# A change to a kernel

A Trainium2 kernel in raw Bass. Each change is traced through the code before it is run; then its result is given, and at the end why.

## The inputs

From the reference program:

~~~python
kernel_name = 'mk_adj_ffn_d1_adj_r2_495cfe'
_drawn_inputs = setup_inputs
def setup_inputs(seed: int=0):
    np.random.seed(seed)
    _w = jnp.asarray
    def _rec_inputs():
        import jax
        import jax.numpy as jnp
        _gk = jax.random.key(seed)
        x = 4.136e-05 + 0.9999 * jax.random.normal(jax.random.fold_in(_gk, 1), (2048, 256), jnp.float32)
        _a = jax.random.bernoulli(jax.random.fold_in(_gk, 2), 0.00195312, (2048, 2048))
        _a = jnp.logical_or(_a, jnp.swapaxes(_a, -1, -2))
        _af = _a.astype(jnp.float32)
        adj = _af
        return (x, adj)
    x, adj = _rec_inputs()
    def _L0_gnn_setup():
        import jax, jax.numpy as jnp
        import numpy as np
        N = 8192
        D_IN = 256
        D_OUT = 256
        AVG_DEG = 32.0
        key = jax.random.key(seed)
        k1, k2, k3, k4 = jax.random.split(key, 4)
        p = AVG_DEG / N
        adjacency = (jax.random.uniform(k1, (N, N)) < p).astype(jnp.float32)
        adjacency = jnp.maximum(adjacency, adjacency.T)
        node_degree = jnp.sum(adjacency, axis=1, keepdims=True) + 1.0
        x = jax.random.normal(k2, (N, D_IN), dtype=jnp.float32)
        W = jax.random.normal(k3, (D_IN, D_OUT), dtype=jnp.float32) * (1.0 / np.sqrt(D_IN))
        b = jax.random.normal(k4, (D_OUT,), dtype=jnp.float32) * 0.01
        return {'x': x, 'adjacency': adjacency, 'node_degree': node_degree, 'W': W, 'b': b}
    _L0_gnn_all = _L0_gnn_setup()
    _L0_gnn_in = {k: v for k, v in _L0_gnn_all.items() if k in ('W', 'b')}
    del _L0_gnn_all
    def _L0_ffn_setup():
        import jax, jax.numpy as jnp
        import numpy as np
        E = 8
        K = 1
        D = 256
        I = 1024
        B, T = (2, 1024)
        key = jax.random.key(seed)
        ks = jax.random.split(key, 7)
        s = 0.02
        x = jax.random.normal(ks[0], (B, T, D), jnp.float32)
        gate_w = jax.random.normal(ks[1], (E, D), jnp.float32) * s
        w1 = jax.random.normal(ks[2], (E, I, D), jnp.float32) * s
        w2 = jax.random.normal(ks[3], (E, D, I), jnp.float32) * s
        w3 = jax.random.normal(ks[4], (E, I, D), jnp.float32) * s
        sw1 = jax.random.normal(ks[5], (I, D), jnp.float32) * s
        sw2 = jax.random.normal(ks[6], (D, I), jnp.float32) * s
        return {'x': x, 'gate_w': gate_w, 'w1': w1, 'w2': w2, 'w3': w3, 'sw1': sw1, 'sw2': sw2}
    _L0_ffn_all = _L0_ffn_setup()
    _L0_ffn_in = {k: v for k, v in _L0_ffn_all.items() if k in ('gate_w', 'w1', 'w2', 'w3', 'sw1', 'sw2')}
    del _L0_ffn_all
    return {'x': x, 'adj': adj, 'L0_gnn_W': _L0_gnn_in['W'], 'L0_gnn_b': _L0_gnn_in['b'], 'L0_ffn_gate_w': _L0_ffn_in['gate_w'], 'L0_ffn_w1': _L0_ffn_in['w1'], 'L0_ffn_w2': _L0_ffn_in['w2'], 'L0_ffn_w3': _L0_ffn_in['w3'], 'L0_ffn_sw1': _L0_ffn_in['sw1'], 'L0_ffn_sw2': _L0_ffn_in['sw2']}
def setup_inputs(seed=0):
    import zlib
    import numpy as np
    out = dict(_drawn_inputs(seed))
    spreads = {}
    factors = {'L0_gnn_b': 8.0}
    for name, (base, spread) in spreads.items():
        noise = np.random.default_rng([zlib.crc32(name.encode()), seed]).standard_normal(out[name].shape)
        drawn = base * np.exp(spread * noise) if base else spread * noise
        out[name] = jnp.asarray(drawn.astype(out[name].dtype))
    for name, factor in factors.items():
        out[name] = (out[name] * factor).astype(out[name].dtype)
    return out
~~~

## The kernel

This version passes the check below. Parts that the changes do not touch are left out, as marked.

~~~python
# ... lines 1 to 4 stand in the diff
F32R = mybir.dt.float32r
BF16 = mybir.dt.bfloat16
I32 = mybir.dt.int32
U32 = mybir.dt.uint32
ALU = mybir.AluOpType
ACT = mybir.ActivationFunctionType
AX_X = mybir.AxisListType.X
P = 128
BANK = 512
EPS = 1e-5
def gnn_moe(nc, x_in, adj_t, w_in, b_in, gate_t, experts, sw1_t, sw2_t, out):
    N, D = out.shape
    E = gate_t.shape[1]
    I = sw1_t.shape[1]
    NT = N // P
    KD = D // P
    NI = I // P
    QT = BANK // P
    NQ = NT // QT
    CJ = 2
    NC = NT // CJ
    RAW = 4
    TURN = NT - 4
    AR = 4
    HALF = 2 * P
    NB = 2 * NQ * NI
    STEPS = NT + E - 1
# ... lines 32 to 48 left out
    def place(name, shape, dtype, at=None):
        n = size[dtype]
        for k in shape[1:]:
            n *= k
        n = (n + 31) // 32 * 32
        where = top if at is None else at
        t = nc.alloc_sbuf_tensor_at(name, shape, dtype, offset=where[0])
        where[0] += n
        assert where[0] <= nc.sbuf_usable_end, (name, where[0])
        return t
    resid = place("resid", [P, NT, D], F32)
    y_at = [top[0]]
    rows = place("rows", [P, NT, ROW], F32)
    norm = rows[:, :, 0:D]
    xfT_hi = place("xfT_hi", [P, 2, KD, BANK], F32R)
    xfT_lo = place("xfT_lo", [P, 2, KD, BANK], F32R)
    y_rows = place("y_rows", [P, STEPS, D], F32, y_at)
    assert y_at[0] <= top[0]
    gel = place("gel", [P, 2, HALF], F32)
    gel_hi = place("gel_hi", [P, 2, HALF], F32R)
    gel_lo = place("gel_lo", [P, 2, HALF], F32R)
    xs = place("xs", [P, XR, ROW], F32)
    pad_row = place("pad_row", [P, ROW], F32)
    xsT_hi = place("xsT_hi", [P, KD, P], F32R)
    xsT_lo = place("xsT_lo", [P, KD, P], F32R)
    ident = place("ident", [P, P], F32)
    ident_r = place("ident_r", [P, P], F32R)
    ones = place("ones", [P, P], BF16)
    before = place("before", [P, P], BF16)
    gate_r = place("gate_r", [P, KD, 2 * E], F32R)
    gate_out = place("gate_out", [P, BANK], F32)
    gate_raw = place("gate_raw", [P, KD, E], F32)
    e_less = place("e_less", [P, NT, E], F32)
    k128 = place("k128", [P, E, NT], F32)
    s_iota = place("s_iota", [P, STEPS, E], F32)
    upto = place("upto", [P, E, E], F32)
    eps = place("eps", [P, 1], F32)
    stats = place("stats", [P, QT, 6], F32)
# ... lines 87 to 92 stand in the diff
    logit = place("logit", [P, NT, E], F32)
    top1 = place("top1", [P, QT], F32)
    choice = place("choice", [P, QT], F32)
    hot = place("hot", [P, QT, E], F32)
    hot_b = place("hot_b", [P, NT, E], BF16)
    r_a = place("r_a", [P, QT, E], F32)
    rank_base = place("rank_base", [P, E], F32)
    first_row = place("first_row", [P, E], F32)
    counts = place("counts", [P, E], F32)
    gap = place("gap", [P, E], F32)
    weight = place("weight", [P, 3, QT], F32)
    tiles = place("tiles", [P, E], F32)
    ends = place("ends", [P, E], F32)
    r_e = place("r_e", [P, E, NT], F32)
    r_s = place("r_s", [P, STEPS, E], F32)
    pos_f = place("pos_f", [P, QT], F32)
    fill_row = place("fill_row", [P, E], I32)
    step_row = place("step_row", [P, STEPS], I32)
    step_at = place("step_at", [P, STEPS], F32)
    pos = place("pos", [P, NT], U32)
    step_f = place("step_f", [P, STEPS], F32)
    step_chunks = place("step_chunks", [P, STEPS], I32)
    step_i = place("step_i", [P, STEPS], I32)
    step_slot = place("step_slot", [P, STEPS], I32)
    end_i = place("end_i", [P, E], I32)
    table_use = place("table_use", [P, 1], F32)
    row_token = place("row_token", [P, STEPS], U32)
    sw_at = [top[0]]
    sw1_hi = place("sw1_hi", [P, KD, I], F32R)
    sw1_lo = place("sw1_lo", [P, KD, I], F32R)
    sw2_r = place("sw2_r", [P, NI, 2, D], F32R)
    sil = place("sil", [P, I], F32, sw_at)
    hid = place("hid", [P, I], F32, sw_at)
    hidT_hi = place("hidT_hi", [P, NI, P], F32R, sw_at)
    hidT_lo = place("hidT_lo", [P, NI, P], F32R, sw_at)
    eraw_more = place("eraw_more", [P, EC - ER, ECW], F32, sw_at)
    assert sw_at[0] <= top[0]
    eraw = place("eraw", [P, ER, ECW], F32)
    front = [top[0]]
    ering = place("ering", [P, 2, 2, WCOL], F32R)
    zz = place("zz", [P, NT, 2, D], F32R, front)
    araw = place("araw", [P, RAW, CJ, BANK], F32, front)
    a_hi = place("a_hi", [P, AR, BANK], F32R, front)
    a_lo = place("a_lo", [P, AR, BANK], F32R, front)
    sw1_raw = place("sw1_raw", [P, KD, I], F32, front)
    sw2_raw = place("sw2_raw", [P, NI, D], F32, front)
    w_raw = place("w_raw", [P, KD, D], F32, front)
    w_hi = place("w_hi", [P, KD, D], F32R, front)
    w_lo = place("w_lo", [P, KD, D], F32R, front)
    bias = place("bias", [P, D], F32, front)
    agg_at = [front[0]]
    xnT_hi = place("xnT_hi", [P, 2, KD, P], F32R, front)
    xnT_lo = place("xnT_lo", [P, 2, KD, P], F32R, front)
    agg = place("agg", [P, QT, D], F32, agg_at)
# ... lines 147 to 154 stand in the diff
    STORE_FROM = 3 * EC + ER
    with ExitStack() as ctx:
        bank = [ctx.enter_context(nc.psum_tensor(f"bank{i}", [P, BANK], F32)) for i in range(8)]
        def acc(q, it):
            return bank[(4 if q % 2 else 0) + it]
        def other(q):
            return 0 if q % 2 else 4
        def xf_bank(q, b):
            return bank[other(q + 1) + b]
        def gate_bank(q):
            return bank[4 if q == NQ - 1 else other(q + 1) + 2]
        def logit_in(q):
            return bank[(4, 0, 7, 5)[q]][:, 0:QT * 2 * E]
        def rank_in(q, first, n):
            at = QT * 2 * E + first
            return bank[(4, 0, 7, 5)[q]][:, at:at + n]
        def degree_in(q):
            return bank[other(q) + (3 if q > 0 else 1)][:, 0:QT]
        def up_bank(m):
            stage = min(m // (2 * NI), NQ - 2)
            return bank[(4 if m >= (2 * NQ - 1) * NI else other(stage + 1)) + m % 2]
        def shared_bank(hq, k):
            if hq % 2:
                return acc(min(hq // 2 + 1, NQ - 1), 2 + k)
            return bank[other(min(hq // 2, NQ - 2) + 1) + 2 + k]
        def sem(name):
            return ctx.enter_context(nc.semaphore(name))
# ... lines 182 to 190 left out
        dve_consts = sem("dve_consts")
# ... lines 192 to 196 left out
        var_ready = sem("var_ready")
# ... lines 198 to 206 left out
        z_copied = sem("z_copied")
        bias_added = sem("bias_added")
        adj_hi_ok = sem("adj_hi_ok")
        adj_lo_ok = sem("adj_lo_ok")
        adj_counted = sem("adj_counted")
        agg_tile = sem("agg_tile")
        agg_sum = sem("agg_sum")
        deg_ps = sem("deg_ps")
        dinv_ok = sem("dinv_ok")
        agg_copied = sem("agg_copied")
        agg_free = sem("agg_free")
        xfT_ps = sem("xfT_ps")
        xfT_hi_ok = sem("xfT_hi_ok")
        xfT_lo_ok = sem("xfT_lo_ok")
        gate_ps = sem("gate_ps")
        gate_copied = sem("gate_copied")
        logit_ps = sem("logit_ps")
        logit_ok = sem("logit_ok")
        sh_ps = sem("sh_ps")
        sh_gelu = sem("sh_gelu")
        sh_hi = sem("sh_hi")
        sh_lo = sem("sh_lo")
        sh_used = sem("sh_used")
        sh_free = sem("sh_free")
        hot_ok = sem("hot_ok")
        rank_ps = sem("rank_ps")
# ... lines 233 to 239 stand in the diff
        filled = sem("filled")
        ehi_first = [sem(f"ehi_first{h}") for h in range(3)]
        ehi_loaded = [sem(f"ehi_loaded{h}") for h in range(3)]
        eraw_loaded = [sem(f"eraw_loaded{s}") for s in range(EC)]
        elo_ok = sem("elo_ok")
        xs_loaded = [sem(f"xs_loaded{s}") for s in range(XR)]
        xsT_ps = sem("xsT_ps")
        xsT_hi_ok = sem("xsT_hi_ok")
        xsT_lo_ok = sem("xsT_lo_ok")
        up_ps = sem("up_ps")
        silu_ok = sem("silu_ok")
        hid_ok = sem("hid_ok")
        hidT_ps = sem("hidT_ps")
        hidT_hi_ok = sem("hidT_hi_ok")
        hidT_lo_ok = sem("hidT_lo_ok")
        steps_done = sem("steps_done")
        y_copied = sem("y_copied")
        y_ok = sem("y_ok")
        token_ok = sem("token_ok")
        x2_stored = sem("x2_stored")
        out_stored = sem("out_stored")
        def two_tiles(xfT, q, b):
            return xfT[:, q % 2, :, b * HALF:(b + 1) * HALF].rearrange("p k (t n) -> p t k n", t=2)
        def raw_at(e, c):
            slot = c % ER if isinstance(e, int) and e < 2 else c
            return slot, eraw[:, slot, :] if slot < ER else eraw_more[:, slot - ER, :]
# ... lines 266 to 284 left out
        def _(sp):
            def rows_of_x(first, last, loaded):
                sp.dma_start(resid[:, first:last, :], x_in[:, first:last, :]).then_inc(loaded, 16)
# ... lines 288 to 304 left out
            def rows_of_out(first, last):
                sp.dma_start(out[first * P:last * P, :].rearrange("(t p) d -> p t d", p=P), resid[:, first:last, :]
# ... lines 307 to 340 left out
        def _(pool):
# ... lines 342 to 370 left out
            def adj_lows(q, first, last):
                for j in range(first, last):
# ... lines 373 to 402 left out
                    h = EP.index(c * ECW)
                    if first:
                        pool.wait_ge(ehi_first[h], 16)
                    else:
                        pool.wait_ge(ehi_loaded[h], e * 16)
                raw_slot, raw = raw_at(e, c)
                pool.wait_ge(eraw_loaded[raw_slot], raws_loaded(e, c))
                pool.tensor_tensor(ering[:, slot, 1, c * ECW:(c + 1) * ECW], raw,
                                   ering[:, slot, 0, c * ECW:(c + 1) * ECW].bitcast(F32),
                                   ALU.subtract).then_inc(elo_ok, 1)
            def expert(e, slot, last=None, ahead=None, next_at=EC - 3):
                for c in range(EC):
                    static = isinstance(e, int)
                    if c == EC // 4 and last is not None:
                        pool.wait_ge(steps_done, last)
                        if static:
                            low(e, slot, c)
                        expert_high(e, slot, 2)
                        if static:
                            continue
                    if c == next_at and ahead is not None:
                        pool.wait_ge(xsT_ps, ahead)
                        if static:
                            low(e, slot, c)
                        expert_high(e + 1, 1 - slot, 0)
                        expert_high(e + 1, 1 - slot, 1)
# ... lines 429 to 434 stand in the diff
                    pool.indirect_dma_start(out=sorted_x,
                                            out_offset=bass.IndirectOffsetOnAxis(ap=pos[:, t:t + 1], axis=0),
                                            in_=rows[:, t, :], in_offset=None).then_inc(scattered, 16)
            first_lows()
            adj_lows(1, 0, AR)
            for q in range(1, NQ):
                adj_lows(q, AR, NT)
                if q >= 2:
# ... lines 443 to 448 stand in the diff
            shared_lows(LAST, 2)
            pool.wait_ge(agg_sum, NQ)
            pool.wait_ge(adj_counted, NQ * NT)
# ... lines 452 to 463 stand in the diff
                shared_lows(LAST + 18 + 2 * i, 2)
            pool.wait_ge(elo_ok, MORE)
            for c in range(MORE, EC):
                low(0, 0, c, True)
            pool.wait_ge(routed, 1)
            expert(1, 1, ahead=end_of(0), next_at=EC - 1)
            with pool.Fori(1, E // 2 - 1) as pair:
                for u in range(2):
                    expert(pair * 2 + u, u, end_of(pair * 2 + (u - 2)), ahead=end_of(pair * 2 + (u - 1)))
            expert(E - 2, 0, end_of(E - 4), ahead=end_of(E - 3))
            expert(E - 1, 1, end_of(E - 3))
            pool.wait_ge(x2_stored, 16 * (1 + NT // 2))
            for s in range(STEPS):
                pool.wait_ge(token_ok, s + 1)
                pool.wait_ge(y_ok, s + 1)
                pool.indirect_dma_start(out=out, out_offset=bass.IndirectOffsetOnAxis(ap=row_token[:, s:s + 1], axis=0),
                                        in_=y_rows[:, s, :], in_offset=None, bounds_check=NT * P - 1,
                                        oob_is_err=False, compute_op=ALU.add).then_inc(out_stored, 16)
        @block.scalar
        def _(act):
            act.dma_start(w_raw[:], w_in.rearrange("(k p) n -> p k n", p=P)).then_inc(w_loaded, 16)
            def load_table(function):
                act.activation(table_use[:], eps[:], function)
            def stds(k, first=0, last=QT):
                act.wait_ge(var_ready, QT * k + last)
                act.activation(std[:, first:last], mv[:, first:last, 1], ACT.Sqrt, bias=eps[:, 0:1]
                               ).then_inc(std_ready, 1)
            def scaled_rows(t, k):
                act.wait_ge(scale_ready, k)
                act.activation(norm[:, t, :], resid[:, t, :], ACT.Identity, bias=shift[:, t % QT:t % QT + 1],
                               scale=rstd[:, t % QT:t % QT + 1]).then_inc(ln_ready, 1)
# ... lines 495 to 510 left out
            act.wait_ge(dve_consts, 1)
            load_table(ACT.Sqrt)
            stds(0, 0, 1)
# ... lines 514 to 518 left out
            stds(0, 1, QT)
            act.wait_ge(consts, 1)
            act.activation(ident_r[:], ident[:], ACT.Copy).then_inc(split_hi, 1)
            xn_high(1)
            LATER = (6, 9)
            for t in range(NT):
                z_high(t)
                if t != 2 and t + 2 < NT:
                    xn_high(4 if t == 3 else t + 2)
                if t % QT == 1 and 1 < t // QT + 1 < NQ:
                    stds(t // QT + 1)
                adj_high(t % (RAW * CJ), t // (RAW * CJ) + 1, t - AR + 1 if t >= AR else None)
                if t == 1:
                    stds(1)
                if t == 3:
                    xn_high(5)
                if QT <= t + 3 < NT:
                    scaled_rows(t + 3, (t + 3) // QT)
                if t == LATER[0]:
                    act.dma_start(gate_raw[:], gate_t.rearrange("(k p) n -> p k n", p=P)).then_inc(gate_loaded, 16)
                    act.dma_start(sw1_raw[:], sw1_t.rearrange("(k p) n -> p k n", p=P)).then_inc(shared_loaded, 16)
                elif t == LATER[1]:
                    act.dma_start(sw2_raw[:], sw2_t.rearrange("(k p) n -> p k n", p=P)).then_inc(shared_loaded, 16)
            def adj_highs(q, first, last):
                for j in range(first, last):
                    n = q * NT + j
                    adj_high(n % (RAW * CJ), n // (RAW * CJ) + 1, n - AR + 1)
            def copy_sums(q):
# ... lines 547 to 555 stand in the diff
                    act.activation(two_tiles(xfT_hi, q, b),
                                   xf_bank(q, b)[:, :].rearrange("p (t k n) -> p t k n", t=2, k=KD),
                                   ACT.Copy).then_inc(xfT_hi_ok, 1)
            def shared_blocks(first, n):
                def one(u, m, early):
                    act.wait_ge(sh_ps, m + 1)
                    if not early:
                        act.wait_ge(sh_lo, m - 1)
                    act.activation(gel[:, u, :], up_bank(first + u)[:, 0:HALF], ACT.Gelu).then_inc(sh_gelu, 1)
                    act.wait_ge(sh_gelu, m + 1)
                    if not early:
                        act.wait_ge(sh_used, m - 1)
                    act.activation(gel_hi[:, u, :], gel[:, u, :], ACT.Copy).then_inc(sh_hi, 1)
                skip = 2 if first == 0 else 0
                for m in range(skip):
                    one(m, m, True)
                if n - skip == 2:
                    for u in range(2):
                        one(u, first + skip + u, False)
                else:
                    with act.Fori(0, (n - skip) // 2) as m:
                        for u in range(2):
                            one(u, m * 2 + (first + skip + u), False)
            def split_gate():
                act.wait_ge(gate_loaded, 16)
                act.activation(gate_r[:, :, 0:E], gate_raw[:], ACT.Copy).then_inc(split_hi, 1)
# ... lines 582 to 584 left out
                    act.wait_ge(agg_free, QT)
                if i >= 4:
                    act.wait_ge(sw_lo_ok, i - (3 if i < 6 else 1))
                raw = shared_piece(i, sw1_raw, sw2_raw)
                act.activation(piece_bank(i), raw, ACT.Copy)
                act.activation(shared_piece(i, sw1_hi, sw2_r[:, :, 0, :]), raw, ACT.Copy).then_inc(sw_hi_ok, 1)
            adj_highs(1, 0, AR)
            copy_sums(0)
            for q in range(1, NQ):
                if q == 1:
                    split_gate()
                for j in range(AR, NT - 1):
                    adj_highs(q, j, j + 1)
                    if q == 1 and AR + 2 <= j < AR + 10:
                        shared_piece_high(j - AR - 2)
                    if j == AR + 3:
                        stds(NQ + q - 1)
                    if AR + 4 <= j < AR + 6:
                        for i in range(2):
                            scaled_rows((q - 1) * QT + 2 * (j - AR - 4) + i, NQ + q - 1)
                xfT_highs(q - 1)
                adj_highs(q, TURN + AR - 1, NT)
                load_table(ACT.Gelu)
                copy_sums(q)
                if q == 1:
                    act.wait_ge(consts, 2)
# ... lines 611 to 628 stand in the diff
                act.dma_start(xs[:, u, :], sorted_x[bass.ds(row, P), :]).then_inc(xs_loaded[u], 16)
            def rows_high(n):
                act.wait_ge(xsT_ps, n)
                act.activation(xsT_hi[:], xsT_in(n - 1).rearrange("p (k n) -> p k n", k=KD), ACT.Copy
                               ).then_inc(xsT_hi_ok, 1)
            def silus(s):
                for h in range(IH):
                    act.wait_ge(up_ps, s * IH + (h + 1))
                    act.activation(sil[:, h * BANK:(h + 1) * BANK], bank[h][:, :], ACT.Silu).then_inc(silu_ok, 1)
            def y_copy(s):
                act.wait_ge(steps_done, s + 2)
                act.activation(y_rows[:, bass.ds(s, 1), :].rearrange("p a d -> p (a d)"), bank[6][:, 0:D],
                               ACT.Copy).then_inc(y_copied, 1)
            def hid_highs(s):
                for h in range(IH):
                    act.wait_ge(hidT_ps, s * IH + (h + 1))
                    act.activation(hidT_hi[:, h * 4:(h + 1) * 4, :],
                                   bank[4 + h][:, :].rearrange("p (k n) -> p k n", n=P), ACT.Copy
                                   ).then_inc(hidT_hi_ok, 1)
            def step(s, u):
                if not isinstance(s, int) or s + 2 < STEPS:
                    act.wait_ge(hid_ok, (s - 1) * IH)
                    load_rows(s + 2, (u + 2) % XR)
                silus(s)
                if not isinstance(s, int) or s + 1 < STEPS:
                    rows_high(s + 2)
                y_copy(s - 1)
                hid_highs(s)
            act.wait_ge(routed, 1)
            rows_high(1)
            shared_blocks(NB - 2, 2)
            load_table(ACT.Silu)
            silus(0)
            rows_high(2)
            hid_highs(0)
            with act.Fori(0, (STEPS - 3) // XR) as i:
                for u in range(XR):
                    step(i * XR + (1 + u), (1 + u) % XR)
            for s in range(STEPS - 2, STEPS):
                step(s, s % XR)
            y_copy(STEPS - 1)
        @block.vector
        def _(dve):
            selfs = [0]
            def chained(ins):
                selfs[0] += 1
                ins.then_inc(dve_self, 1)
# ... lines 676 to 681 stand in the diff
            def aggregates(first=0, last=QT):
                settle()
                for i in range(first, last):
                    dve.bn_aggr(mv[:, i, :], stats[:, i, :]).then_inc(var_ready, 1)
            def variances(tiles_of):
                statistics(tiles_of, 0, QT)
                aggregates()
            def normalize(k, tiles_of, first=0, last=QT):
# ... lines 690 to 695 stand in the diff
            def scales(k):
                dve.wait_ge(std_ready, k + 2)
                dve.wait_ge(ln_ready, k * QT)
                chained(dve.reciprocal(rstd[:], std[:]))
                settle()
                dve.scalar_tensor_tensor(shift[:], mv[:, :, 0], -1.0, rstd[:], ALU.mult, ALU.mult
                                         ).then_inc(scale_ready, 1)
            def group(q):
                return range(q * QT, (q + 1) * QT)
            def xn_low(t):
                dve.wait_ge(xnT_hi_ok, t + 1)
                dve.tensor_tensor(xnT_lo[:, t % 2], bank[4 + t % 2][:, 0:D].rearrange("p (k n) -> p k n", k=KD),
                                  xnT_hi[:, t % 2].bitcast(F32), ALU.subtract).then_inc(xnT_lo_ok, 1)
            def z_low(t):
                dve.wait_ge(z_hi_ok, t + 1)
                if t >= QT:
                    dve.wait_ge(z_copied, t + 1 - QT)
                dve.tensor_tensor(zz[:, t, 1, :], bank[6 + t % 2][:, 0:D], zz[:, t, 0, :].bitcast(F32),
                                  ALU.subtract).then_inc(z_ok, 1)
            def z_and_bias(t):
                if t == 0:
                    dve.wait_ge(bias_loaded, 16)
                dve.tensor_tensor(norm[:, t, :], bank[6 + t % 2][:, 0:D], bias[:], ALU.add).then_inc(bias_added, 1)
            def add_bias(q):
                dve.wait_ge(z_copied, q * QT)
                for t in group(q):
                    dve.tensor_tensor(norm[:, t, :], norm[:, t, :], bias[:], ALU.add).then_inc(bias_added, 1)
            def count_chunk(q, r, loads, n, first):
# ... lines 724 to 727 left out
                else:
                    dve.wait_ge(adj_counted, n * CJ)
                    dve.scalar_tensor_tensor(into, araw[:, r, :, :], 0.0, into, ALU.not_equal, ALU.add
                                             ).then_inc(adj_counted, CJ)
            dve.wait_ge(x_first, 16)
            statistics(group(0), 0, 1)
            aggregates(0, 1)
            normalize(0, group(0), 0, 1)
# ... lines 736 to 739 left out
            statistics(group(0), 1, 2)
            xn_low(0)
            statistics(group(0), 2, QT)
            aggregates(1, QT)
            normalize(0, group(0), 1, QT)
            xn_low(1)
            for t in range(NT):
# ... lines 747 to 754 left out
                if i == 0 and g < NQ:
# ... lines 756 to 758 left out
                    statistics(group(g), 0 if g == 1 else 2, QT)
# ... lines 760 to 762 left out
                elif i == QT - 1 and g + 1 < NQ:
                    dve.wait_ge(x_loaded[g + 1], 16)
                    statistics(group(g + 1), 0, 2)
# ... lines 766 to 774 left out
            def shared_pieces(first, last):
                for i in range(first, last):
# ... lines 777 to 780 left out
            def count_chunks(q, first, last):
                for c in range(first, last):
                    n = q * NC + c
                    count_chunk(q, c % RAW, n // RAW + 1, n, c == 0)
            def inverse_degree(q):
# ... lines 786 to 788 left out
                dve.reciprocal(dinv2[:], deg[:]).then_inc(dinv_ok, 1)
            def first_products(q):
                dve.wait_ge(dinv_ok, q + 1)
                dve.wait_ge(bias_added, (q + 1) * QT)
                for it, t in enumerate(group(q)):
                    dve.wait_ge(agg_copied, q * QT + it + 1)
                    low = acc(q, it)[:, D:2 * D]
                    chained(dve.scalar_tensor_tensor(low, low, dinv2[:, it:it + 1], norm[:, t, :], ALU.mult, ALU.add))
            def finish_gnn(q):
                settle()
                for it in range(QT):
                    low = acc(q, it)[:, D:2 * D]
                    chained(dve.scalar_tensor_tensor(low, agg[:, it, :], dinv2[:, it:it + 1], low,
                                                     ALU.mult, ALU.add))
                settle()
                for it, t in enumerate(group(q)):
                    dve.scalar_tensor_tensor(resid[:, t, :], acc(q, it)[:, D:2 * D], 0.0, resid[:, t, :],
                                             ALU.max, ALU.add).then_inc(agg_free, 1)
# ... lines 807 to 817 left out
            def logits(q):
# ... lines 819 to 824 left out
                dve.tensor_tensor(at, part(0), at, ALU.add).then_inc(logit_ok, 1)
            def add_shared(hq):
                dve.wait_ge(sh_used, (hq + 1) * NI)
                for k in range(2):
                    chained(dve.tensor_tensor(resid[:, hq * 2 + k, :], shared_bank(hq, k)[:, 0:D],
                                              resid[:, hq * 2 + k, :], ALU.add))
                settle()
                for k in range(2):
                    dve.tensor_tensor(resid[:, hq * 2 + k, :], shared_bank(hq, k)[:, D:2 * D],
                                      resid[:, hq * 2 + k, :], ALU.add).then_inc(sh_free, 1)
            def step(ins):
                chained(ins)
                settle()
            def over_e(ap):
                return ap.rearrange("p (t a) -> p t a", a=1).to_broadcast([P, QT, E])
            def per_e(ap, n):
                return ap.rearrange("p (a e) -> p a e", a=1).to_broadcast([P, n, E])
            def choose(q):
                at = logit[:, q * QT:(q + 1) * QT, :]
                less = e_less[:, 0:QT, :]
                dve.wait_ge(logit_ok, q + 1)
                step(dve.tensor_reduce(top1[:], at, AX_X, ALU.max))
                step(dve.tensor_tensor(hot[:], at, over_e(top1[:]), ALU.is_equal))
                step(dve.tensor_tensor(r_a[:], hot[:], less, ALU.mult))
                step(dve.tensor_reduce(choice[:], r_a[:], AX_X, ALU.min))
                step(dve.tensor_tensor(hot[:], less, over_e(choice[:]), ALU.is_equal))
                dve.tensor_copy(hot_b[:, q * QT:(q + 1) * QT, :], hot[:]).then_inc(hot_ok, 1)
                dve.tensor_tensor(weight[:, 0, :], top1[:], top1[:], ALU.subtract).then_inc(z_top_ok, 1)
            def read_ranks(q):
                dve.wait_ge(rank_ps, q + 1)
                step(dve.tensor_tensor(r_a[:], rank_in(q, 0, QT * E).rearrange("p (t e) -> p t e", e=E),
                                       per_e(rank_base[:], QT), ALU.add))
                dve.tensor_tensor(rank_base[:], rank_in(q, QT * E, E), rank_base[:], ALU.add).then_inc(rank_read, 1)
            def place_rows(q):
# ... lines 859 to 869 stand in the diff
            count_chunks(1, 0, 2)
            inverse_degree(0)
            first_products(0)
            finish_gnn(0)
            dve.wait_ge(consts, 11)
            for q in range(1, NQ):
                if q > 1:
                    count_chunks(q, 0, 2)
                    dve.wait_ge(ln_ready, NT + (q - 1) * QT)
                variances(group(q - 1))
                count_chunks(q, 2, 3)
                if q == 1:
                    shared_pieces(0, 1)
                scales(NQ + q - 1)
                if q == 1:
                    shared_pieces(1, 3)
                else:
                    add_bias(q)
                count_chunks(q, 3, RAW)
                if q == 1:
                    shared_pieces(3, 5)
                count_chunks(q, RAW, RAW + 1)
                if q == 1:
                    shared_pieces(5, 7)
                count_chunks(q, RAW + 1, NC - 2)
                if q == 1:
                    shared_pieces(7, 8)
                    split_gate()
                xfT_lows(q - 1)
                if q == 1:
                    add_bias(q)
                count_chunks(q, NC - 2, NC)
                copy_gate(q - 1)
                inverse_degree(q)
                first_products(q)
                finish_gnn(q)
# ... lines 906 to 911 stand in the diff
                    read_ranks(q - 1)
                    place_rows(q - 1)
# ... lines 914 to 920 stand in the diff
            def low_chunk(c):
                if c * ECW in EP:
                    dve.wait_ge(ehi_first[EP.index(c * ECW)], 16)
                dve.wait_ge(eraw_loaded[c % ER], (c // ER + 1) * 16)
                dve.tensor_tensor(ering[:, 0, 1, c * ECW:(c + 1) * ECW], eraw[:, c % ER, :],
                                  ering[:, 0, 0, c * ECW:(c + 1) * ECW].bitcast(F32),
                                  ALU.subtract).then_inc(elo_ok, 1)
            for c in range(EARLY):
                low_chunk(c)
            copy_gate(NQ - 1)
            logits(NQ - 1)
            choose(NQ - 1)
            add_shared(2 * (NQ - 2))
            read_ranks(NQ - 1)
            place_rows(NQ - 1)
            settle()
            dve.tensor_copy(fill_row[:], rank_base[:]).then_inc(counted, 1)
            step(dve.tensor_tensor(counts[:], rank_base[:], first_row[:], ALU.subtract))
            step(dve.tensor_tensor(r_e[:], counts[:].rearrange("p (e a) -> p e a", a=1).to_broadcast([P, E, NT]),
                                   k128[:], ALU.is_gt))
            step(dve.tensor_reduce(tiles[:], r_e[:], AX_X, ALU.add))
            step(dve.tensor_scalar(tiles[:], tiles[:], 1.0, None, ALU.max))
            step(dve.tensor_tensor(r_e[:, :, 0:E], per_e(tiles[:], E), upto[:], ALU.mult))
            step(dve.tensor_reduce(ends[:], r_e[:, :, 0:E], AX_X, ALU.add))
            step(dve.tensor_tensor(r_s[:], per_e(ends[:], STEPS), s_iota[:], ALU.is_le))
            step(dve.tensor_reduce(step_f[:], r_s[:], AX_X, ALU.add))
            step(dve.tensor_scalar(step_i[:], step_f[:], float(E - 1), None, ALU.min))
            step(dve.tensor_scalar(step_slot[:], step_i[:], 1, None, ALU.bitwise_and))
            step(dve.tensor_scalar(step_f[:], step_f[:], float(E - 1), float(EC), ALU.min, ALU.mult))
            step(dve.tensor_scalar(step_chunks[:], step_f[:], float(EUP), None, ALU.add))
            step(dve.tensor_scalar(end_i[:], ends[:], 1.0, None, ALU.add))
            step(dve.tensor_scalar(gap[:], tiles[:], float(-P), float(REGION), ALU.mult, ALU.add))
            step(dve.tensor_tensor(r_s[:], r_s[:], per_e(gap[:], STEPS), ALU.mult))
            step(dve.tensor_reduce(step_f[:], r_s[:], AX_X, ALU.add))
            step(dve.tensor_tensor(step_f[:], step_f[:], step_at[:], ALU.add))
# ... lines 956 to 964 left out
            dve.wait_ge(sh_used, LAST + DVE_AT)
            for m in range(LAST + DVE_AT, NB):
# ... lines 967 to 971 left out
                if m == LAST + DVE_AT:
                    add_shared(2 * NQ - 2)
            def hids(s, u):
                for h in range(IH):
                    dve.wait_ge(silu_ok, s * IH + (h + 1))
                    dve.scalar_tensor_tensor(hid[:, h * BANK:(h + 1) * BANK], bank[2 + h][:, :],
                                             xs[:, u, D + 1:D + 2],
                                             sil[:, h * BANK:(h + 1) * BANK], ALU.mult, ALU.mult
# ... lines 980 to 987 left out
            def y_add(s):
                dve.wait_ge(y_copied, s + 1)
                y = y_rows[:, bass.ds(s, 1), :].rearrange("p a d -> p (a d)")
                dve.tensor_tensor(y, bank[6][:, D:2 * D], y, ALU.add).then_inc(y_ok, 1)
# ... lines 992 to 1008 left out
        def _(pe):
# ... lines 1010 to 1129 left out
            def shared_up(m):
                hq, ib = m // NI, m % NI
# ... lines 1132 to 1134 left out
                if m == (2 * NQ - 1) * NI:
# ... lines 1136 to 1144 left out
            def shared_down(m):
                hq, ib = m // NI, m % NI
# ... lines 1147 to 1157 left out
                for k in range(2):
                    pe.matmul(shared_bank(hq, k)[:, :], gel_hi[:, m % 2, k * P:(k + 1) * P],
                              sw2_r[:, ib, :, :].rearrange("p h d -> p (h d)"), start=ib == 0, stop=False)
                    ins = pe.matmul(shared_bank(hq, k)[:, 0:D], gel_lo[:, m % 2, k * P:(k + 1) * P],
                                    sw2_r[:, ib, 0, :], start=False, stop=ib == NI - 1)
# ... lines 1163 to 1185 left out
            for q in range(1, NQ):
# ... lines 1187 to 1191 left out
                if q < NQ - 1:
                    shared((q - 1) * 2 * NI, 2 * NI, {6: lambda: gate_back(q - 1), EARLY_RANKS_AT: lambda: ranks(q - 1)})
            shared(LAST, 4 * NI, {6: lambda: gate_back(NQ - 2), THIRD_RANKS_AT: lambda: ranks(NQ - 2),
                                  XF_AT: lambda: xf_transposes(NQ - 1), GATE_AT: lambda: gate(NQ - 1), GATE_AT + 1: lambda: gate_back(NQ - 1),
                                  RANKS_AT: lambda: ranks(NQ - 1), 4 * NI - 1: lambda: rows_transpose(0, 0, 1)}, False)
# ... lines 1197 to 1215 left out
            def hid_transposes(s):
                for h in range(IH):
# ... lines 1218 to 1220 left out
                    for k in range(NI // IH):
# ... lines 1222 to 1224 left out
            def down(s):
# ... lines 1226 to 1230 left out
                for k in range(NI):
                    if k % (NI // IH) == 0:
                        pe.wait_ge(hidT_lo_ok, s * IH + (k // (NI // IH) + 1))
                    w2 = ering[:, bass.ds(slot, 1), :, W2AT + k * D:W2AT + (k + 1) * D].rearrange("p a h n -> p (a h) n")
                    pe.matmul(bank[6][:, :], hidT_hi[:, k, :], w2, start=k == 0, stop=False)
                    ins = pe.matmul(bank[6][:, 0:D], hidT_lo[:, k, :],
                                    ering[:, bass.ds(slot, 1), 0, W2AT + k * D:W2AT + (k + 1) * D].rearrange(
                                        "p a n -> p (a n)"),
                                    start=False, stop=k == NI - 1)
# ... lines 1240 to 1264 left out
def kernel(x, adj, L0_gnn_W, L0_gnn_b, L0_ffn_gate_w, L0_ffn_w1, L0_ffn_w2, L0_ffn_w3, L0_ffn_sw1, L0_ffn_sw2):
    import numpy as np
    import concourse.bacc as bacc
    from concourse.bass_utils import run_bass_kernel_spmd
# ... lines 1269 to 1292 left out
~~~

## The check

Each version is built for the chip and then run in the instruction-level simulator with its race detector on. The run must end, and the outputs must be finite and agree with the reference within bounds. A version can fail by a data race, a semaphore race, a deadlock, NaN or inf, wrong values, a read of memory that it has not written, or a refusal by the build. The simulator fills memory that was never written with NaN and refuses most reads of bytes that still belong to an earlier tile.

## Change 1, to the kernel above

~~~diff
--- before.py
+++ after.py
@@ -1,4 +1,5 @@
 from contextlib import ExitStack
+import math
 import concourse.bass as bass
 from concourse import mybir
 F32 = mybir.dt.float32
@@ -87,6 +88,8 @@
     mv = place("mv", [P, QT, 2], F32)
     rstd = place("rstd", [P, QT], F32)
     std = place("std", [P, QT], F32)
+    e_base = place("e_base", [P, QT], F32)
+    minus_half = place("minus_half", [P, QT], F32)
     shift = place("shift", [P, QT], F32)
     deg = place("deg", [P, QT], F32)
     dinv2 = place("dinv2", [P, QT], F32)
@@ -147,8 +150,7 @@
     count = place("count", [P, 2, CJ, BANK], BF16, front)
     assert front[0] <= top[0], (front[0], top[0])
     LAST = (NQ - 2) * 2 * NI
-    EARLY_RANKS_AT, STD_AT, THIRD_RANKS_AT, XF_AT, GATE_AT, RANKS_AT = 9, 8, 9, 10, 13, 16
-    LATE_TANH_AT = 16
+    EARLY_RANKS_AT, THIRD_RANKS_AT, XF_AT, GATE_AT, RANKS_AT = 9, 9, 10, 13, 16
     DVE_AT = 26
     EARLY, MORE = 4, 8
     FIRST_ROWS = 3
@@ -233,7 +235,9 @@
         rank_read = sem("rank_read")
         routed = sem("routed")
         z_top_ok = sem("z_top_ok")
-        tanh_ok = sem("tanh_ok")
+        exp_ok = sem("exp_ok")
+        var_eps = sem("var_eps")
+        last_rstd = sem("last_rstd")
         pos_ok = sem("pos_ok")
         counted = sem("counted")
         scattered = sem("scattered")
@@ -429,6 +433,9 @@
                         if static:
                             continue
                     low(e, slot, c)
+            def exp_of_z(q):
+                pool.wait_ge(z_top_ok, q + 1)
+                pool.tensor_tensor(weight[:, 2, :], e_base[:], weight[:, 0, :], ALU.pow).then_inc(exp_ok, 1)
             def scatter(q, first, last):
                 pool.wait_ge(pos_ok, q + 1)
                 for t in range(q * QT + first, q * QT + last):
@@ -443,6 +450,7 @@
                     scatter(q - 2, 0, QT)
                 if q < NQ - 1:
                     shared_lows((q - 1) * 2 * NI, NI)
+                    exp_of_z(q - 1)
                     for j in range(AR):
                         adj_lows(q + 1, j, j + 1)
                         shared_lows((q - 1) * 2 * NI + NI + j * NI // AR, NI // AR)
@@ -452,12 +460,18 @@
             for h in range(3):
                 expert_high(0, 0, h, ehi_first)
                 shared_lows(LAST + 2 + 2 * h, 2)
+                if h == 1:
+                    pool.wait_ge(var_eps, 1)
+                    pool.tensor_tensor(rstd[:], std[:], minus_half[:], ALU.pow).then_inc(last_rstd, 1)
+            exp_of_z(NQ - 2)
             shared_lows(LAST + 8, 2)
             pool.wait_ge(ln_ready, 2 * NT)
             for h in range(3):
                 expert_high(1, 1, h)
             for i in range(QT):
                 scatter(2, i, i + 1)
+                if i == QT - 1:
+                    exp_of_z(NQ - 1)
                 shared_lows(LAST + 10 + 2 * i, 2)
             for i in range(QT):
                 scatter(3, i, i + 1)
@@ -547,9 +561,6 @@
                 act.wait_ge(agg_sum, q + 1)
                 for it in range(QT):
                     act.activation(agg[:, it, :], acc(q, it)[:, 0:D], ACT.Copy).then_inc(agg_copied, 1)
-            def tanh_of_z(q):
-                act.wait_ge(z_top_ok, q + 1)
-                act.activation(weight[:, 1, :], weight[:, 0, :], ACT.Tanh, scale=0.5).then_inc(tanh_ok, 1)
             def xfT_highs(q):
                 for b in range(2):
                     act.wait_ge(xfT_ps, 2 * q + b + 1)
@@ -611,18 +622,12 @@
                     act.dma_start(sorted_x[SPARE:SPARE + P, :], pad_row[:]).then_inc(filled, 16)
                 if q < NQ - 1:
                     shared_blocks((q - 1) * 2 * NI, NI)
-                    tanh_of_z(q - 1)
                     for j in range(AR):
                         adj_highs(q + 1, j, j + 1)
                         shared_blocks((q - 1) * 2 * NI + NI + j * NI // AR, NI // AR)
-            shared_blocks(LAST, STD_AT)
-            stds(2 * NQ - 1)
-            tanh_of_z(NQ - 2)
-            shared_blocks(LAST + STD_AT, XF_AT - STD_AT)
+            shared_blocks(LAST, XF_AT)
             xfT_highs(NQ - 1)
-            shared_blocks(LAST + XF_AT, LATE_TANH_AT - XF_AT)
-            tanh_of_z(NQ - 1)
-            shared_blocks(LAST + LATE_TANH_AT, 3 * NI - LATE_TANH_AT)
+            shared_blocks(LAST + XF_AT, 3 * NI - XF_AT)
             shared_blocks(LAST + 3 * NI, NI - 2)
             def load_rows(s, u):
                 row = act.value_load(step_row[0:1, bass.ds(s, 1)], min_val=0, max_val=SPARE)
@@ -676,6 +681,8 @@
             def settle():
                 dve.wait_ge(dve_self, selfs[0])
             dve.memset(eps[:], EPS).then_inc(dve_consts, 1)
+            dve.memset(e_base[:], math.e).then_inc(dve_consts, 1)
+            dve.memset(minus_half[:], -0.5).then_inc(dve_consts, 1)
             def statistics(tiles_of, first, last):
                 for i in range(first, last):
                     chained(dve.bn_stats(stats[:, i, :], resid[:, tiles_of[i], :]))
@@ -690,6 +697,8 @@
                 dve.wait_ge(std_ready, k + 2 if k > 0 else 1 if first == 0 else 2)
                 chained(dve.reciprocal(rstd[:, first:last], std[:, first:last]))
                 settle()
+                rows_of(tiles_of, first, last)
+            def rows_of(tiles_of, first, last):
                 for i, t in list(enumerate(tiles_of))[first:last]:
                     dve.tensor_scalar(norm[:, t, :], resid[:, t, :], mv[:, i, 0:1], rstd[:, i:i + 1],
                                       ALU.subtract, ALU.mult).then_inc(ln_ready, 1)
@@ -859,11 +868,7 @@
                 dve.wait_ge(rank_read, q + 1)
                 step(dve.tensor_tensor(r_a[:], r_a[:], hot[:], ALU.mult))
                 chained(dve.tensor_reduce(pos_f[:], r_a[:], AX_X, ALU.add))
-                dve.wait_ge(tanh_ok, q + 1)
-                step(dve.tensor_scalar(weight[:, 2, :], weight[:, 1, :], -1.0, 1.0, ALU.mult, ALU.add))
-                step(dve.reciprocal(weight[:, 2, :], weight[:, 2, :]))
-                step(dve.scalar_tensor_tensor(weight[:, 2, :], weight[:, 1, :], 1.0, weight[:, 2, :],
-                                              ALU.add, ALU.mult))
+                dve.wait_ge(exp_ok, q + 1)
                 step(dve.reciprocal(weight[:, 1, :], weight[:, 2, :]))
                 step(dve.tensor_tensor(rows[:, q * QT:(q + 1) * QT, D + 1], weight[:, 1, :], weight[:, 2, :], ALU.mult))
                 dve.tensor_copy(pos[:, q * QT:(q + 1) * QT], pos_f[:]).then_inc(pos_ok, 1)
@@ -906,6 +911,8 @@
                 if q == NQ - 1:
                     dve.wait_ge(ln_ready, NT + q * QT)
                     variances(group(q))
+                    dve.wait_ge(var_ready, 2 * NT)
+                    dve.tensor_scalar(std[:], mv[:, :, 1], EPS, None, ALU.add).then_inc(var_eps, 1)
                 logits(q - 1)
                 if q < NQ - 1:
                     choose(q - 1)
@@ -914,7 +921,8 @@
                     add_shared(2 * (q - 1))
                     add_shared(2 * (q - 1) + 1)
             choose(NQ - 2)
-            normalize(2 * NQ - 1, group(NQ - 1))
+            dve.wait_ge(last_rstd, 1)
+            rows_of(group(NQ - 1), 0, QT)
             read_ranks(NQ - 2)
             place_rows(NQ - 2)
             xfT_lows(NQ - 1)
~~~

### Trace

1. Diff in order.
 - `import math`.
 - Two new SBUF tensors, `e_base` and `minus_half`, [P, 4] F32.
 - `STD_AT` and `LATE_TANH_AT` are dropped. The other constants keep their values: 9, 9, 10, 13, 16.
 - Semaphore `tanh_ok` is replaced by `exp_ok`, `var_eps` and `last_rstd`.
 - Pool gains `exp_of_z(q)`, called for q-1 in the loop, then for NQ-2 and NQ-1. It also gains a pow that writes `rstd` at h == 1.
 - ACT loses `tanh_of_z` and `stds(2*NQ-1)`, and its last block runs are merged.
 - DVE gains two memsets on `dve_consts`, a `rows_of` split out of `normalize`, a shorter `place_rows`, a `std` write with `var_eps`, and a `last_rstd` wait in place of the last `normalize`.

2. Sizes. N=2048 gives NT=16, QT=4, NQ=4; I=1024 gives NI=8, LAST=32, NB=64. The two new tensors take 16 bytes each, padded to 32, so 64 bytes per partition. The lines that would give the SBUF total are partly left out, and growth is tiny. The overlays `sw_at` and `front` start from `top` and shift together with it.

3. `dve_consts` now receives three increments, while ACT still has `act.wait_ge(dve_consts, 1)`. Can the wait be met by a memset other than that of `eps`? All three run on one engine in program order and `eps` is first. The Trainium skill describes VectorE's queue as strict FIFO, so the first increment is that of `eps`. ACT reads only `eps` behind this wait. Other counted waits, such as `var_ready` at 1 and then 4, rest on the same ordering.

4. Who orders the new constants before Pool reads them? `e_base` is written by the second DVE memset. Pool reads it after `pool.wait_ge(z_top_ok, q + 1)`, whose increment comes from a far later DVE instruction in `choose(q)`. `minus_half` likewise precedes the `var_eps` instruction. Both are written once, whole, under their own names. A DVE read-after-write hazard would concern DVE's own reads, and there are none here. The completion order of one engine covers both reads.

5. Legality. The pows are Pool `tensor_tensor` on SBUF F32 operands of [P, 4] each; none touches PSUM. `std` is written from `mv[:, :, 1]`, [P, 4] strided, with one add. The Trainium skill does not say whether pow is accepted by Pool's two-tensor form; that leaves some doubt, and nothing printed refuses it.

6. Values of the weight. `choose` writes `weight[:, 0, :] = top1 - top1 = 0`. Before, tanh(0)=0 gave 1/(1-0)=1 and (0+1)*1=1 in `weight[:, 2, :]`. Now e^0=1 is put there. The remaining lines take the reciprocal, 1, and the product, 1, so the row weight is the same.

7. Reuse of `weight`. Could Pool overwrite `weight[:, 2, :]` for q+1 while DVE reads it for q? `z_top_ok` reaches q+2 only in `choose(q+1)`. DVE issues that after `place_rows(q)`, whose reads are `step` calls that settle. For q=2 and 3, `place_rows(NQ - 2)` precedes `choose(NQ - 1)`. Could `choose(q+1)` overwrite `weight[:, 0, :]` under Pool's read? `place_rows(q)` first waits `exp_ok` q+1, incremented by that Pool read. `exp_ok` counts 1, 2, 3, 4 from four calls. Both directions are ordered.

8. `std` and `rstd` for the last group. `std` was last written by ACT in `stds(6)`; DVE's `scales(6)` waited `std_ready` 8, read it with a chained reciprocal and settled. DVE then writes `std` after `variances(group(3))` and `dve.wait_ge(var_ready, 2 * NT)`. `var_ready` rises by 4 for each of eight groups, 32 in all, and this is the last. So `mv` is complete, and ACT has no later `stds` reading it.

9. Does Pool's write of `rstd` race ACT's `scaled_rows`? ACT's last such rows are group 2 of the second norm, `ln_ready` 16+12=28. DVE executes `dve.wait_ge(ln_ready, NT + q * QT)`, 28 for q=3, before `var_eps`. Pool waits `var_eps`, so ACT's reads are behind it. DVE's own reads of `rstd`, for `shift`, are earlier on DVE than the `var_eps` instruction.

10. Last normalization. `rows_of(group(NQ - 1), 0, QT)` reads `rstd` after `last_rstd` 1, and `mv` after the earlier 32. (var+eps)^-0.5 equals the reciprocal of the Sqrt with eps as bias. The function writes `norm` and increments `ln_ready` four times, reaching 32, which Pool awaits after `shared_lows(LAST + 8, 2)`. `rows_of` is defined before any call of `normalize` runs.

11. Deadlock, early quarters. For q=1, Pool does lows 0 to 7, then waits `z_top_ok` 1. DVE needs `logits(0)`, which PE's `gate_back(0)` feeds at block 6; ACT runs eight blocks without waiting beyond `sh_lo` and `sh_used`. Pool has supplied the lows to index 7, so DVE reaches `choose(0)` and then takes `exp_ok` 1. PE's ranks stand at index 9, waited on by DVE only after `choose`. q=2 repeats this with 16 added to the block index. ACT sat in the same place before.

12. Deadlock, last quarter. Pool does lows 32-33, then 34-35 and 36-37, then waits `var_eps`. DVE increments that before `logits(2)`, with no Pool wait in between among the printed lines. Then lows 38-39 and `exp_of_z(2)`: it needs `choose(2)`, fed by `gate_back(2)` at index 6, while lows cover indices 0 to 7. DVE then passes `last_rstd` and supplies `ln_ready` 32. Ranks at index 9 need no low past 38, so `pos_ok` 3 comes and `scatter(2, ...)` proceeds.

13. `exp_of_z(3)` stands at i=3, after lows up to LAST+15. It needs `choose(3)`, behind `logits(3)`; PE's `gate_back` is at index 14, `GATE_AT` at 13, `XF_AT` at 10. DVE before that does `place_rows(2)`, `xfT_lows(3)` (ACT's `xfT_highs(3)` after ten blocks) and `low_chunk`, whose `ehi_first` loads Pool has already issued. The bodies of PE's block loop are left out; index 14 appears reachable with sixteen lows, and the old code held ACT at 16 blocks for the same event. No cycle shows.

14. ACT block runs: `shared_blocks(32, 10)` gives five trips and `shared_blocks(42, 14)` gives seven, then 6 and the final 2, so 32 blocks in total. Each run is even, so slot u still equals m % 2. The Sqrt removed here leaves Gelu active; any table loads the build adds are fewer than before.

15. Weighing. The riskiest new access is Pool's write of `rstd` against ACT's reads, closed by the DVE wait on `ln_ready` 28 ahead of `var_eps`. The remaining doubts are pow on Pool and the unseen PE loop at index 14. The forecast is that the version passes.

Verdict before the run: it passes the check (chance of passing: 80 in 100).

### Result

The version passed the check. It also gave the right result on a Trainium2 chip.

## Why change 1 passed

A near version failed with a data race:

~~~text
PsumBankConflict: PSUM bank conflict (core 0): PE WRITE(bank1) and the earlier Activation READ(bank1) both use PSUM bank 1, partitions 0-31, and nothing orders them: the earlier instruction is Activation instruction #316 and engine PE is only synchronized with Activation instructions through #315.
Prior Instruction I-2004 : ACT Activation wait:S[sh_lo]>=R[Activation_tmp_2001] out=[dt.float32@gel_54_set+256:[[512, 128], [1, 256]]] in=[dt.float32@bank1_set:[[512, 128], [1, 256]], 0, 1, 0] func=ActivationFunctionType.Gelu  update:S[sh_gelu]++1
[cut]
~~~

From that version to this one:

~~~diff
--- before.py
+++ after.py
@@ -151,5 +151,5 @@
     assert front[0] <= top[0], (front[0], top[0])
     LAST = (NQ - 2) * 2 * NI
-    EARLY_RANKS_AT, THIRD_RANKS_AT, XF_AT, GATE_AT, RANKS_AT = 9, 8, 9, 12, 15
+    EARLY_RANKS_AT, THIRD_RANKS_AT, XF_AT, GATE_AT, RANKS_AT = 9, 9, 10, 13, 16
     DVE_AT = 26
     EARLY, MORE = 4, 8
@@ -626,7 +626,8 @@
                         adj_highs(q + 1, j, j + 1)
                         shared_blocks((q - 1) * 2 * NI + NI + j * NI // AR, NI // AR)
-            shared_blocks(LAST, XF_AT + 1)
+            shared_blocks(LAST, XF_AT)
             xfT_highs(NQ - 1)
-            shared_blocks(LAST + XF_AT + 1, 4 * NI - 2 - XF_AT - 1)
+            shared_blocks(LAST + XF_AT, 3 * NI - XF_AT)
+            shared_blocks(LAST + 3 * NI, NI - 2)
             def load_rows(s, u):
                 row = act.value_load(step_row[0:1, bass.ds(s, 1)], min_val=0, max_val=SPARE)
~~~

The easiest place to break was ACT's merged runs of shared blocks. `up_bank(first + u)` is computed when the code is built, so one `act.Fori` reads the same two banks on every trip. For blocks 32 to 55 `up_bank` gives banks 0 and 1; from `(2 * NQ - 1) * NI` = 56 on it gives 4 and 5. `shared_blocks(LAST + XF_AT, 3 * NI - XF_AT)` ends after block 55, and `shared_blocks(LAST + 3 * NI, NI - 2)` starts at 56, so no run crosses the switch.

The near version used one run, `shared_blocks(LAST + XF_AT + 1, 4 * NI - 2 - XF_AT - 1)`, which started below 56 and ended after block 61. Its Gelu kept reading banks 0 and 1 for blocks 56 to 61. The message fits: I-2004 is a Gelu with a register wait, as in the loop, into `gel` at +256 (u = 1), reading bank1, and a PE write of bank1 is ordered only through Activation #315. Likely that write is a later transpose placed in bank1 once the shared blocks had moved to 4 and 5; the message names neither the write's purpose nor the trip.

The rule comes from the printed code; that such a pair conflicts comes from the message, and the Trainium skill's PSUM page agrees. The near version on a chip: not run.

The trace in hindsight. The forecast was right. One sentence of step 11 is false as written: ACT's `one` waits not only on `sh_lo` and `sh_used` but also on `sh_ps`, which PE must raise, and on its own `sh_gelu`. The step's conclusion held.

Step 9 decided the `rstd` hand-over, and its 28 recounts: 16 + 12 increments against `NT + q * QT` = 16 + 12. Step 14 recounts as well (5, 7 and 3 trips, 32 blocks with the final 2), but it tests only parity and the `gel` slot. It does not compute `up_bank`, so the bank switch at block 56, which the near version's run crossed, was left untested although both functions are printed.

Step 5's open question, pow as a Pool `tensor_tensor`, is settled by the pass and the right result on the chip. Step 13 rests on PE's left-out loop, and step 14's remark on table loads is a guess about the build; the run settles that no deadlock occurs.

To carry over. When runs of a loop are merged or re-split, check that every bank or slot chosen from the run's first index while building stays the right one for all its trips, here by computing `up_bank` at the run's first and last block.
